# A change to a kernel

A Trainium2 kernel in raw Bass for eight cores. Each change is traced through the code before it is run; then its result is given, and at the end why.

## The inputs

From the reference program:

~~~python
kernel_name = 'mk_seq_postln_d1_jaxref_1024_abcb57'
def setup_inputs(seed: int = 0):
    np.random.seed(seed)
    _w = jnp.asarray
    def _L0_attn_setup():
        import jax, jax.numpy as jnp
        import numpy as np
        NUM_HEADS = 16
        HIDDEN = 1024
        ATTN_DIM = 64
        HEAD_OUT = 64
        OUT_DIM = 1024
        BATCH, SEQ = (2, 2048)
        def _split_heads(y, h):
            b, s, _ = y.shape
            return y.reshape(b, s, h, -1).transpose(0, 2, 1, 3)
        key = jax.random.key(seed)
        ks = jax.random.split(key, 9)
        s_in = 1.0 / np.sqrt(HIDDEN)
        s_o = 1.0 / np.sqrt(NUM_HEADS * HEAD_OUT)
        return {'x': jax.random.normal(ks[0], (BATCH, SEQ, HIDDEN), dtype=jnp.float32), 'Wq': jax.random.uniform(ks[1], (HIDDEN, NUM_HEADS * ATTN_DIM), jnp.float32, -s_in, s_in), 'bq': jax.random.uniform(ks[2], (NUM_HEADS * ATTN_DIM,), jnp.float32, -s_in, s_in), 'Wk': jax.random.uniform(ks[3], (HIDDEN, NUM_HEADS * ATTN_DIM), jnp.float32, -s_in, s_in), 'bk': jax.random.uniform(ks[4], (NUM_HEADS * ATTN_DIM,), jnp.float32, -s_in, s_in), 'Wv': jax.random.uniform(ks[5], (HIDDEN, NUM_HEADS * HEAD_OUT), jnp.float32, -s_in, s_in), 'bv': jax.random.uniform(ks[6], (HIDDEN, NUM_HEADS * HEAD_OUT)[1:], jnp.float32, -s_in, s_in), 'Wo': jax.random.uniform(ks[7], (NUM_HEADS * HEAD_OUT, OUT_DIM), jnp.float32, -s_o, s_o), 'bo': jax.random.uniform(ks[8], (OUT_DIM,), jnp.float32, -s_o, s_o)}
    _L0_attn_in = _L0_attn_setup()
    def _L0_ffn_setup():
        import jax, jax.numpy as jnp
        import numpy as np
        N_EMBD = 1024
        N_STATE = 4096
        key = jax.random.key(seed)
        k_x, k_w1, k_b1, k_w2, k_b2 = jax.random.split(key, 5)
        x = jax.random.normal(k_x, (4, 2048, N_EMBD), dtype=jnp.float32)
        w1 = jax.random.normal(k_w1, (N_EMBD, N_STATE), dtype=jnp.float32) * (1.0 / np.sqrt(N_EMBD))
        b1 = jax.random.normal(k_b1, (N_STATE,), dtype=jnp.float32) * 0.02
        w2 = jax.random.normal(k_w2, (N_STATE, N_EMBD), dtype=jnp.float32) * (1.0 / np.sqrt(N_STATE))
        b2 = jax.random.normal(k_b2, (N_EMBD,), dtype=jnp.float32) * 0.02
        return {'x': x, 'w1': w1, 'b1': b1, 'w2': w2, 'b2': b2}
    _L0_ffn_in = _L0_ffn_setup()
    _d = {
        "L0_attn_x": _L0_attn_in["x"],
        "L0_attn_Wq": _L0_attn_in["Wq"],
        "L0_attn_bq": _L0_attn_in["bq"],
        "L0_attn_Wk": _L0_attn_in["Wk"],
        "L0_attn_bk": _L0_attn_in["bk"],
        "L0_attn_Wv": _L0_attn_in["Wv"],
        "L0_attn_bv": _L0_attn_in["bv"],
        "L0_attn_Wo": _L0_attn_in["Wo"],
        "L0_attn_bo": _L0_attn_in["bo"],
        "L0_ffn_w1": _L0_ffn_in["w1"],
        "L0_ffn_b1": _L0_ffn_in["b1"],
        "L0_ffn_w2": _L0_ffn_in["w2"],
        "L0_ffn_b2": _L0_ffn_in["b2"],
    }
    _x0 = _d["L0_attn_x"]
    _d["L0_attn_x"] = jax.random.normal(jax.random.fold_in(jax.random.key(seed), 1), (8, 4096, 1024), dtype=_x0.dtype)
    del _x0
    return _d
~~~

## The kernel

This version passes the check below. Parts that the changes do not touch are left out, as marked.

~~~python
import numpy as np
from contextlib import ExitStack
import concourse.bass as bass
import concourse.mybir as mybir
from concourse.bass_utils import run_bass_kernel_spmd
F32 = mybir.dt.float32
BF16 = mybir.dt.bfloat16
AF = mybir.ActivationFunctionType
ALU = mybir.AluOpType
AXX = mybir.AxisListType.X
S = 4096
E = 1024
NP = 8
NQ = 8
NHC = 32
NDS = 16
ND = NQ * NP * NDS
NES = 8
NW = 10
NWB = 96
VW = 32 * 192
LAG = 2
EPS = 1e-5
SCALE = 0.125
U_T, U_F1, U_F2, U_END = 64, 80, 336, 592
QUOTA = [4] * 16 + [0, 0] + [4] * 52 + [64, 4, 4, 30] + [4] * 53 + [6]
L_GELU = (70, 73)
START = 4
KG = 7 * 8
NG = 52
G_T, G_F1, G_F2 = 8, 12, 44
CUM = [sum(QUOTA[:i + 1]) for i in range(len(QUOTA))]
def due(u):
    return next(i for i, c in enumerate(CUM) if c >= u)
def group_base(pq):
    return KG + NG * pq
def f2_order():
    seq = [(0, h) for h in range(LAG)]
    for h in range(LAG, NHC):
        seq += [(1, h - LAG), (0, h)]
    return seq + [(1, h) for h in range(NHC - LAG, NHC)]
F2_SEQ = f2_order()
F2_ENDS = (F2_SEQ.index((0, NHC - 1)) + 1, 64)
CHUNKS = [("x", 0), ("q", 0), ("q", 1), ("v", 0), ("v", 1), ("x", 1), ("x", 2), ("x", 3),
          ("k", 0), ("k", 1), ("x", 4), ("x", 5), ("x", 6), ("x", 7)]
ACT_CASTS = {-1: (0, 1, 2), 1: (3,), 4: (4,), 7: (5, 6), 11: (7, 8), 15: (9, 10), 19: (11,),
             23: (12,), 27: (13,)}
DVE_CASTS = {-1: (0, 1, 2, 3, 4), 3: (5, 6), 7: (7,), 11: (8,), 15: (9, 10), 19: (11,),
             23: (12,), 27: (13,)}
def build():
    nc = bass.Bass("TRN2", target_bir_lowering=False)
    def dram_in(name, shape):
        return nc.dram_tensor(name, shape, F32, kind="ExternalInput").ap()
# ... lines 54 to 68 left out
    y_d = nc.dram_tensor("y", [S, E], F32, kind="ExternalOutput").ap()
    def scratch(name, shape):
        return nc.dram_tensor(name, shape, BF16, kind="Internal").ap()
# ... lines 72 to 76 left out
    with ExitStack() as st0:
        def SB(*a):
            return st0.enter_context(nc.sbuf_tensor(*a))
        def PS(*a):
            return st0.enter_context(nc.psum_tensor(*a))
        def sem(name):
            return st0.enter_context(nc.semaphore(name))
        ld_c, ld_id = sem("ld_c"), sem("ld_id")
        ld_st = [sem("ld_st0"), sem("ld_st1")]
        act_cast, dve_cast = sem("act_cast"), sem("dve_cast")
        ld_wo = sem("ld_wo")
        q_out = [sem("q_out0"), sem("q_out1")]
        v_out = [sem("v_out0"), sem("v_out1")]
        k_out = [sem("k_out0"), sem("k_out1")]
        cast_w1, cast_w2 = sem("cast_w1"), sem("cast_w2")
        dve_const, dve_xsum, dve_mean = sem("dve_const"), sem("dve_xsum"), sem("dve_mean")
        pe_q, act_q = sem("pe_q"), sem("act_q")
        pe_v, dve_v = sem("pe_v"), sem("dve_v")
        pe_kap, dve_kap = sem("pe_kap"), sem("dve_kap")
        pe_k0, dve_k0 = sem("pe_k0"), sem("dve_k0")
        ld_k = [sem("ld_k0"), sem("ld_k1")]
        ld_v = [sem("ld_v0"), sem("ld_v1")]
        ld_q = [sem(f"ld_q{i}") for i in range(NP)]
        pe_s, act_exp = sem("pe_s"), sem("act_exp")
        pe_pv, pe_o = sem("pe_pv"), sem("pe_o")
        dve_raw, dve_dd = sem("dve_raw"), sem("dve_dd")
        dve_rc, dve_norm = sem("dve_rc"), sem("dve_norm")
        pe_fill, dve_fill = sem("pe_fill"), sem("dve_fill")
        ld_h = [sem("ld_h0"), sem("ld_h1")]
        gp_bo, gp_b2 = sem("gp_bo"), sem("gp_b2")
        dve_st, dve_agg, act_ln, act_rs = sem("dve_st"), sem("dve_agg"), sem("act_ln"), sem("act_rs")
        dve_h1b, gp_h1, dve_y = sem("dve_h1b"), sem("gp_h1"), sem("dve_y")
        ld_w = [sem(f"ld_w{i}") for i in range(NW)]
        pe_w2, act_gelu = sem("pe_w2"), sem("act_gelu")
        out_y = [sem("out_y0"), sem("out_y1")]
        eps_pp = SB("eps_pp", [128, 1], F32)
        idb = SB("idb", [128, 128], BF16)
        bq_pp = SB("bq_pp", [128, 8], F32)
        bk_pp = SB("bk_pp", [128, 8], F32)
        kap_pp = SB("kap_pp", [128, 8], F32)
        b1_pp = SB("b1_pp", [128, NHC], F32)
        xpart = SB("xpart", [128, NQ * 8], F32)
        xmean = SB("xmean", [128, 8], F32)
# ... lines 120 to 127 left out
        with ExitStack() as stA:
            def SBA(*a):
                return stA.enter_context(nc.sbuf_tensor(*a))
# ... lines 131 to 142 left out
        o_sb = [SB(f"o_sb{i}", [128, S], BF16) for i in range(2)]
        wo_sb = SB("wo_sb", [128, 8 * E], BF16)
        es_sb = [SB(f"es_sb{i}", [128, 1024], BF16) for i in range(NES)]
        v_sb = [SB(f"v_sb{i}", [128, VW], BF16) for i in range(2)]
        h_sb = [[SB(f"h_sb{i}_{t}", [128, E], F32) for t in range(4)] for i in range(2)]
        h1b_sb = [SB(f"h1b_sb{i}", [128, E], BF16) for i in range(2)]
        h1T_sb = SB("h1T_sb", [128, 8 * 512], BF16)
        hT_sb = SB("hT_sb", [128, NHC * 512], BF16)
        w_sb = w_lo + [SB(f"w_sb{i}", [128, 1024], BF16) for i in range(6, NW)]
        ps_s = [PS("ps_s0", [128, 1024], F32), PS("ps_s1", [128, 1024], F32)]
        ps_od = [PS("ps_od0", [128, 512], F32), PS("ps_od1", [128, 512], F32)]
        pf = [PS("pf0", [128, 512], F32), PS("pf1", [128, 512], F32)]
        qbank = [ps_s[i // 2][:, (i % 2) * 512:(i % 2 + 1) * 512] for i in range(4)]
        vbank = [ps_od[0], ps_od[1], pf[0], pf[1]]
        def block_starts(J):
            if J >= 128 + START and (J - START) % 128 == 0:
                return J // 128 - 1
            return None
        def chunk_dst(i, half):
            kind, n = CHUNKS[i]
            dst = {"x": xT, "q": wq_sb, "k": wk_sb, "v": wv_sb}[kind]
            return dst[:, n * 4096 + half * 2048: n * 4096 + half * 2048 + 2048]
        def wait_chunk(e, kind, n):
            i = CHUNKS.index((kind, n))
            e.wait_ge(act_cast, i + 1)
            e.wait_ge(dve_cast, i + 1)
        def pe_stage_a(e):
            for st in range(NQ):
                wait_chunk(e, "x", st)
                if st == 0:
                    wait_chunk(e, "q", 1)
                for fc in range(8):
                    n = st * 8 + fc
                    if n >= 4:
                        e.wait_ge(act_q, n - 3)
                    for cc in range(8):
                        m = e.matmul(qbank[n % 4],
                                     wq_sb[:, cc * E + fc * 128: cc * E + (fc + 1) * 128],
                                     xT[:, (st * 8 + cc) * 512:(st * 8 + cc + 1) * 512],
                                     start=(cc == 0), stop=(cc == 7))
                    m.then_inc(pe_q, 1)
                for j in range(4):
                    for half in range(2):
                        n = st * 8 + j * 2 + half
                        if n == 0:
                            wait_chunk(e, "v", 1)
                        if n >= 4:
                            e.wait_ge(dve_v, n - 3)
                        for cc in range(8):
                            x0 = (st * 8 + cc) * 512 + j * 128
                            m = e.matmul(vbank[n % 4][:], xT[:, x0:x0 + 128],
                                         wv_sb[:, cc * E + half * 512: cc * E + (half + 1) * 512],
                                         start=(cc == 0), stop=(cc == 7))
                        m.then_inc(pe_v, 1)
            wait_chunk(e, "k", 1)
            e.wait_ge(dve_mean, 2)
            e.wait_ge(act_q, 64)
            for fc in range(8):
                for cc in range(8):
                    m = e.matmul(ps_s[0][:, fc:fc + 1],
                                 wk_sb[:, cc * E + fc * 128: cc * E + (fc + 1) * 128],
                                 xmean_b[:, cc:cc + 1], start=(cc == 0), stop=(cc == 7))
            m.then_inc(pe_kap, 1)
            for st in range(NQ):
                if st < 4:
                    e.wait_ge(dve_v, 61 + st)
                else:
                    e.wait_ge(dve_k0, st - 3)
                for cc in range(8):
                    m = e.matmul(vbank[st % 4][:], wk_sb[:, cc * E: cc * E + 128],
                                 xT[:, (st * 8 + cc) * 512:(st * 8 + cc + 1) * 512],
                                 start=(cc == 0), stop=(cc == 7))
                m.then_inc(pe_k0, 1)
            e.wait_ge(dve_kap, 1)
            e.wait_ge(dve_k0, 8)
            e.wait_ge(dve_const, 3)
        def pe_kproj(e, J):
            n = J // 2
            p, st = n // 8 + 1, n % 8
            if J % 2 == 0 and n >= 2:
                e.wait_ge(dve_fill, n - 1)
            for cc in range(4 * (J % 2), 4 * (J % 2) + 4):
                m = e.matmul(pf[n % 2][:],
                             wk_sb[:, cc * E + p * 128: cc * E + (p + 1) * 128],
                             xT[:, (st * 8 + cc) * 512:(st * 8 + cc + 1) * 512],
                             start=(cc == 0), stop=(cc == 7))
            if J % 2:
                m.then_inc(pe_fill, 1)
        def pe_scores(e, g):
            pair, kc = g // 32, g % 32
            qc, p = pair // NP, pair % NP
            if kc == 0:
                if qc:
                    e.wait_ge(ld_k[p % 2], 16 * ((pair - NP) // 2 + 1))
                    e.wait_ge(ld_q[p], 16 * qc)
                elif p:
                    e.wait_ge(dve_fill, 8 * p)
            if g >= 2:
                e.wait_ge(act_exp, g - 1)
            for hh in range(2):
                m = e.matmul(ps_s[g % 2][:, hh * 512:(hh + 1) * 512],
                             k_sb[p % 2][hh * 64:(hh + 1) * 64, kc * 128:(kc + 1) * 128],
                             q_sb[hh * 64:(hh + 1) * 64, p * 512:(p + 1) * 512],
                             start=True, stop=True, tile_position=(hh * 64, 0))
            m.then_inc(pe_s, 1)
        def pe_values(e, j):
            pair, dj = j // NDS, j % NDS
            b = pair % 2
            if j == ND - 1:
                e.wait_ge(act_exp, 2 * ND)
            if dj == 0:
                e.wait_ge(ld_v[b], 16 * (pair // 2 + 1))
            for hh in range(2):
                if dj == 0 and pair:
                    e.wait_ge(dve_raw, 2 * (pair - 1) + hh + 1)
                for g in (2 * j, 2 * j + 1):
                    kc = g % 32
                    v0 = kc * 192 + hh * 64
                    m = e.matmul(ps_od[hh][:], v_sb[b][:, v0:v0 + 128],
                                 es_sb[g % NES][:, hh * 512:(hh + 1) * 512],
                                 start=(kc == 0), stop=(kc == 31))
                if hh == 0 and dj == NDS - 1:
                    m.then_inc(pe_o, 1)
            m.then_inc(pe_pv, 1)
        def pe_bank(e, n):
            e.wait_ge(dve_fill, n - 1)
        def pe_post(e, pq):
            base = group_base(pq)
            l = 0
            for tt in range(4):
                for half in range(2):
                    gi = tt * 2 + half
                    for cc in range(8):
                        while l < due(gi * 8 + cc + 1):
                            yield
                            l += 1
                        if cc == 0:
                            pe_bank(e, base + gi)
                        if gi == 0 and cc == 0:
                            e.wait_ge(ld_wo, 16)
                            e.wait_ge(dve_norm, 2 * NP * (pq + 1))
                        m = e.matmul(pf[gi % 2][:],
                                     o_sb[pq % 2][:, cc * 512 + tt * 128: cc * 512 + (tt + 1) * 128],
                                     wo_sb[:, cc * E + half * 512: cc * E + (half + 1) * 512],
                                     start=(cc == 0), stop=(cc == 7))
                    m.then_inc(pe_fill, 1)
            for tt in range(4):
                gi = G_T + tt
                while l < due(U_T + 4 * tt + 4):
                    yield
                    l += 1
                pe_bank(e, base + gi)
                e.wait_ge(dve_h1b, 4 * pq + tt + 1)
                if pq == 0 and tt == 0:
                    e.wait_ge(ld_id, 16)
                tb = pf[gi % 2][:].bitcast(BF16)
                for cc in range(8):
                    m = e.transpose(tb[:, cc * 128:(cc + 1) * 128],
                                    h1b_sb[tt % 2][:, cc * 128:(cc + 1) * 128], idb[:])
                m.then_inc(pe_fill, 1)
            for hc in range(NHC):
                gi = G_F1 + hc
                n = NWB * pq + hc
                for cc in range(8):
                    while l < due(U_F1 + hc * 8 + cc + 1):
                        yield
                        l += 1
                    if cc == 0:
                        pe_bank(e, base + gi)
                        e.wait_ge(ld_w[n % NW], 16 * (n // NW + 1))
                        if hc == 0:
                            e.wait_ge(dve_fill, base + G_F1)
                    m = e.matmul(pf[gi % 2][:], w_sb[n % NW][:, cc * 128:(cc + 1) * 128],
                                 h1T_sb[:, cc * 512:(cc + 1) * 512],
                                 start=(cc == 0), stop=(cc == 7))
                m.then_inc(pe_fill, 1)
            for q4 in range(4):
                tp = q4 // 2
                for i, (ab, hc) in enumerate(F2_SEQ):
                    while l < due(U_F2 + 64 * q4 + i + 1):
                        yield
                        l += 1
                    gi = G_F2 + 2 * q4 + ab
                    n = NWB * pq + NHC + q4 * 16 + hc // 2
                    if hc == 0:
                        pe_bank(e, base + gi)
                    if ab == 0 and hc % 2 == 0:
                        e.wait_ge(ld_w[n % NW], 16 * (n // NW + 1))
                    if q4 == 0 and ab == 0 and hc in (0, 24):
                        e.wait_ge(act_gelu, 2 * pq + 1 + hc // 24)
                    t0 = hc * 512 + (2 * tp + ab) * 128
                    m = e.matmul(pf[gi % 2][:], hT_sb[:, t0:t0 + 128],
                                 w_sb[n % NW][:, (hc % 2) * 512:(hc % 2 + 1) * 512],
                                 start=(hc == 0), stop=(hc == NHC - 1))
                    if hc == NHC - 1:
                        m.then_inc(pe_fill, 1)
                    elif ab == 1 and hc % 2 == 1:
                        m.then_inc(pe_w2, 1)
        def pe_program(e):
            pe_stage_a(e)
            posts = []
            for J in range(ND + 1):
                if J < ND:
                    pe_scores(e, 2 * J)
                    pe_scores(e, 2 * J + 1)
                if J:
                    pe_values(e, J - 1)
                if J < 2 * KG:
                    pe_kproj(e, J)
                pq = block_starts(J)
                if pq is not None:
                    posts.append(pe_post(e, pq))
                for post in posts:
                    next(post, None)
            for post in posts + [pe_post(e, NQ - 1)]:
                for _ in post:
                    pass
        def act_casts(e, n):
            for i in ACT_CASTS.get(n, ()):
                e.wait_ge(ld_st[i % 2], 16 * (i // 2 + 1))
                e.activation(chunk_dst(i, 0), xst[i % 2][:, 0:2048], AF.Copy).then_inc(act_cast, 1)
        def act_stage_a(e):
            act_casts(e, -1)
            e.wait_ge(ld_c, 16 * 6)
            for st in range(NQ):
                if st >= 3:
                    e.wait_ge(q_out[st % 2], 16 * ((st - 1) // 2))
                for fc in range(8):
# ... lines 371 to 375 left out
                    act_casts(e, n)
        def act_exps(e, g):
            if g == 0:
                e.wait_ge(v_out[0], 64)
                e.wait_ge(v_out[1], 64)
            if g >= NES:
                e.wait_ge(pe_pv, (g - NES) // 2 + 1)
            e.wait_ge(pe_s, g + 1)
            e.activation(es_sb[g % NES][:], ps_s[g % 2][:], AF.Exp,
                         scale=SCALE).then_inc(act_exp, 1)
        def act_rstd(e, pq, which, tp):
            n = 4 * pq + 2 * which + tp
            c = which * 4 + tp * 2
            e.wait_ge(dve_agg, 2 * (n + 1))
            e.activation(lnv_sb[:, c:c + 2], bass.AP(mv_sb, 2 * c + 1, [[16, 128], [2, 2]]),
                         AF.Ln, bias=eps_pp[:, 0:1]).then_inc(act_ln, 1)
            e.wait_ge(act_ln, n + 1)
            e.activation(rs_sb[:, c:c + 2], lnv_sb[:, c:c + 2], AF.Exp,
                         scale=-0.5).then_inc(act_rs, 1)
        def act_post(e, pq):
            base = group_base(pq)
            l = 0
            for tp in range(2):
                while l < due(32 * (tp + 1)) + 2:
                    yield
                    l += 1
                act_rstd(e, pq, 0, tp)
            while l < L_GELU[0]:
                yield
                l += 1
            e.wait_ge(dve_fill, base + G_F1 + 24)
            e.activation(hT_sb[:, 0:24 * 512], hT_sb[:, 0:24 * 512], AF.Gelu).then_inc(act_gelu, 1)
            while l < L_GELU[1]:
                yield
                l += 1
            e.wait_ge(dve_fill, base + G_F1 + 32)
            e.activation(hT_sb[:, 24 * 512:], hT_sb[:, 24 * 512:], AF.Gelu).then_inc(act_gelu, 1)
            for tp in range(2):
                while l < due(U_F2 + 128 * (tp + 1)) + 2:
                    yield
                    l += 1
                act_rstd(e, pq, 1, tp)
        def act_program(e):
            act_stage_a(e)
            posts = []
            for J in range(ND + 1):
                if J < ND:
                    act_exps(e, 2 * J)
                    act_exps(e, 2 * J + 1)
                pq = block_starts(J)
                if pq is not None:
                    posts.append(act_post(e, pq))
                for post in posts:
                    next(post, None)
            for post in posts + [act_post(e, NQ - 1)]:
                for _ in post:
                    pass
        def dve_casts(e, n):
            for i in DVE_CASTS.get(n, ()):
                e.wait_ge(ld_st[i % 2], 16 * (i // 2 + 1))
                e.tensor_copy(chunk_dst(i, 1), xst[i % 2][:, 2048:4096]).then_inc(dve_cast, 1)
        def dve_sums(e, st):
            wait_chunk(e, "x", st)
            e.reduce_sum(xpart[:, st * 8:(st + 1) * 8],
                         bass.AP(xT, st * 4096, [[NQ * 4096, 128], [512, 8], [1, 512]]),
                         axis=AXX).then_inc(dve_xsum, 1)
            if st == NQ - 1:
                e.wait_ge(dve_xsum, NQ)
                e.reduce_sum(xmean[:], bass.AP(xpart, 0, [[NQ * 8, 128], [1, 8], [8, NQ]]),
                             axis=AXX).then_inc(dve_mean, 1)
                e.wait_ge(dve_mean, 1)
                e.tensor_scalar(xmean_b[:], xmean[:], 1.0 / S, None,
                                ALU.mult).then_inc(dve_mean, 1)
        def dve_stage_a(e):
# ... lines 450 to 473 left out
            for st in range(NQ):
                e.wait_ge(pe_k0, st + 1)
                e.tensor_scalar(k_sb[0][:, st * 512:(st + 1) * 512], vbank[st % 4][:],
                                bk_pp[:, 0:1], kap_pp[:, 0:1],
                                ALU.add, ALU.subtract).then_inc(dve_k0, 1)
        def dve_kproj(e, n):
            p, st = n // 8 + 1, n % 8
            if p >= 2 and st == 0:
                e.wait_ge(k_out[p % 2], 16 * (p // 2))
            e.wait_ge(pe_fill, n + 1)
            e.tensor_scalar(k_sb[p % 2][:, st * 512:(st + 1) * 512], pf[n % 2][:],
                            bk_pp[:, p:p + 1], kap_pp[:, p:p + 1],
                            ALU.add, ALU.subtract).then_inc(dve_fill, 1)
        def dve_normalize(e, J):
            pair, dj = J // NDS - 1, J % NDS
            if pair < 0 or dj > 2:
                return
            qc, p = pair // NP, pair % NP
            if dj == 0:
                if pair:
                    e.wait_ge(dve_norm, 2 * pair)
                e.wait_ge(pe_o, pair + 1)
                e.tensor_copy(raw_sb[0][:], ps_od[0][:]).then_inc(dve_raw, 1)
                e.wait_ge(pe_pv, NDS * (pair + 1))
                e.tensor_copy(raw_sb[1][:], ps_od[1][:]).then_inc(dve_raw, 1)
                return
            if dj == 1:
                e.wait_ge(dve_raw, 2 * pair + 2)
                e.tensor_copy(dd_sb[0:64, :], raw_sb[0][64:128, :]).then_inc(dve_dd, 1)
                e.tensor_copy(dd_sb[64:128, :], raw_sb[1][0:64, :]).then_inc(dve_dd, 1)
            half = slice((dj - 1) * 256, dj * 256)
            e.wait_ge(dve_dd, 2 * pair + 2)
            e.reciprocal(dd_sb[:, half], dd_sb[:, half]).then_inc(dve_rc, 1)
            if dj == 2:
                if qc >= 2 and p == 0:
                    e.wait_ge(pe_fill, group_base(qc - 2) + G_T)
                e.wait_ge(dve_rc, 2 * (pair + 1))
                for hh in range(2):
                    rows = slice(64 * hh, 64 * hh + 64)
                    e.tensor_tensor(o_sb[qc % 2][rows, p * 512:(p + 1) * 512], raw_sb[hh][rows, :],
                                    dd_sb[rows, :], ALU.mult).then_inc(dve_norm, 1)
        def dve_stats(e, pq, which, tt, half):
            h = h_sb[pq % 2][tt]
            n = 16 * pq + 8 * which + 2 * tt + half
            c = which * 4 + tt
            e.bn_stats(st_sb[:, tt * 12 + half * 6: tt * 12 + half * 6 + 6],
                       h[:, half * 512:(half + 1) * 512]).then_inc(dve_st, 1)
            return n, c
        def dve_mean_var(e, pq, which, tt):
            c = which * 4 + tt
            e.bn_aggr(mv_sb[:, 2 * c:2 * c + 2], st_sb[:, tt * 12:(tt + 1) * 12]).then_inc(dve_agg, 1)
        def dve_apply(e, pq, which, tt):
            c = which * 4 + tt
            h = h_sb[pq % 2][tt]
            e.wait_ge(act_rs, 4 * pq + 2 * which + tt // 2 + 1)
            if which == 0 and tt >= 2:
                e.wait_ge(pe_fill, group_base(pq) + G_T + tt - 1)
            dst, signal = (h, dve_y) if which else (h1b_sb[tt % 2], dve_h1b)
            e.tensor_scalar(dst[:], h[:], mv_sb[:, 2 * c:2 * c + 1], rs_sb[:, c:c + 1],
                            ALU.subtract, ALU.mult).then_inc(signal, 1)
        def dve_transposed(e, pq, tt):
            gi = G_T + tt
            n = group_base(pq) + gi
            e.wait_ge(pe_fill, n + 1)
            e.tensor_copy(bass.AP(h1T_sb, tt * 128, [[4096, 128], [512, 8], [1, 128]]),
                          pf[gi % 2][:].bitcast(BF16).rearrange("p (c t) -> p c t", c=8),
                          ).then_inc(dve_fill, 1)
        def dve_post(e, pq):
# ... lines 542 to 545 left out
            for tt in range(4):
                for half in range(2):
                    gi = 2 * tt + half
                    cols = slice(half * 512, (half + 1) * 512)
                    while l < due(8 * gi + 8):
                        yield
                        l += 1
                    e.wait_ge(pe_fill, base + gi + 1)
                    e.wait_ge(gp_bo, 4 * pq + tt + 1)
                    e.tensor_tensor(h[tt][:, cols], pf[gi % 2][:], h[tt][:, cols],
                                    ALU.add).then_inc(dve_fill, 1)
                    e.wait_ge(dve_fill, base + gi + 1)
                    dve_stats(e, pq, 0, tt, half)
                nst += 2
# ... lines 560 to 573 left out
            for hc in range(NHC):
                gi = G_F1 + hc
                while l < due(U_F1 + 8 * hc + 8):
                    yield
                    l += 1
                e.wait_ge(pe_fill, base + gi + 1)
                e.tensor_scalar(hT_sb[:, hc * 512:(hc + 1) * 512], pf[gi % 2][:],
                                b1_pp[:, hc:hc + 1], None, ALU.add).then_inc(dve_fill, 1)
            for q4 in range(4):
                tp, half = q4 // 2, q4 % 2
                cols = slice(half * 512, (half + 1) * 512)
                for ab in range(2):
                    tt = 2 * tp + ab
                    gi = G_F2 + 2 * q4 + ab
                    while l < due(U_F2 + 64 * q4 + F2_ENDS[ab]):
                        yield
                        l += 1
                    e.wait_ge(pe_fill, base + gi + 1)
                    e.wait_ge(gp_b2, 4 * pq + tt + 1)
                    e.tensor_tensor(h[tt][:, cols], pf[gi % 2][:], h[tt][:, cols],
                                    ALU.add).then_inc(dve_fill, 1)
                    e.wait_ge(dve_fill, base + gi + 1)
                    dve_stats(e, pq, 1, tt, half)
                    nst += 1
                    if half:
                        e.wait_ge(dve_st, nst)
                        dve_mean_var(e, pq, 1, tt)
                if half:
                    for ab in range(2):
                        while l < due(U_F2 + 64 * q4 + 64) + 3 + ab:
                            yield
                            l += 1
                        dve_apply(e, pq, 1, 2 * tp + ab)
        def dve_program(e):
            dve_stage_a(e)
            posts = []
            for J in range(ND + 3):
                dve_normalize(e, J)
                if J < 2 * KG and J % 2:
                    dve_kproj(e, J // 2)
                pq = block_starts(J)
                if pq is not None:
                    posts.append(dve_post(e, pq))
                for post in posts:
                    next(post, None)
            for post in posts + [dve_post(e, NQ - 1)]:
                for _ in post:
                    pass
        def sp_stage_a(e):
            for i, (kind, n) in enumerate(CHUNKS):
# ... lines 624 to 626 left out
                if kind == "x":
                    src = xt_d[n * 128:(n + 1) * 128, :]
                else:
                    w = {"q": wq_d, "k": wk_d, "v": wv_d}[kind]
                    src = bass.AP(w.tensor, n * 512 * E, [[E, 128], [128 * E, 4], [1, E]])
# ... lines 632 to 634 left out
        def sp_constants(e):
            for src, dst in ((bq_d, bq_pp), (bk_d, bk_pp), (b1_d, b1_pp)):
                e.dma_start(dst[:], src).then_inc(ld_c, 16)
            for src, dst in ((bv_d, bv_bc), (bo_d, bo_bc), (b2_d, b2_bc)):
                e.dma_start(dst[:], bass.AP(src.tensor, 0, [[0, 128], [1, E]])).then_inc(ld_c, 16)
        def sp_load_v(e, pair):
            b = pair % 2
            if pair == 0:
                e.wait_ge(v_out[0], 64)
                e.wait_ge(v_out[1], 64)
                e.wait_ge(q_out[0], 16 * 3)
                e.wait_ge(q_out[1], 16 * 4)
            p = pair % NP
            e.dma_start(v_sb[b][:], v_d[p * 128:(p + 1) * 128, :]).then_inc(ld_v[b], 16)
        def sp_attention(e, J):
            pair = J // NDS
            qc, p = pair // NP, pair % NP
            if J % NDS == 0:
                if pair:
                    e.wait_ge(pe_pv, NDS * pair)
                if qc == 0:
                    if p:
                        e.wait_ge(dve_fill, 8 * p)
                    else:
                        e.wait_ge(dve_k0, 8)
                    e.dma_start(k_d[p * 128:(p + 1) * 128, :], k_sb[p % 2][:]).then_inc(k_out[p % 2], 16)
                if pair + 1 < NQ * NP:
                    sp_load_v(e, pair + 1)
                    p1 = (pair + 1) % NP
                    if pair + 1 >= NP:
                        e.wait_ge(k_out[p1 % 2], 16 * (p1 // 2 + 1))
                        e.dma_start(k_sb[p1 % 2][:], k_d[p1 * 128:(p1 + 1) * 128, :]).then_inc(ld_k[p1 % 2], 16)
                if 1 <= pair and (pair - 1) // NP + 1 < NQ:
                    qn, p0 = (pair - 1) // NP + 1, (pair - 1) % NP
                    e.dma_start(q_sb[:, p0 * 512:(p0 + 1) * 512],
                                q_d[qn * 128:(qn + 1) * 128, p0 * 512:(p0 + 1) * 512],
                                ).then_inc(ld_q[p0], 16)
            if J % 128 == 113:
                if qc == 0:
                    e.wait_ge(pe_fill, KG)
                if qc >= 2:
                    e.wait_ge(out_y[qc % 2], 64 * (qc // 2))
                for tt in range(4):
                    t0 = qc * 512 + tt * 128
                    e.dma_start(h_sb[qc % 2][tt][:], x_d[t0:t0 + 128, :]).then_inc(ld_h[qc % 2], 16)
        def sp_post(e, pq):
            l = 0
            for tt in range(4):
                while l < due(U_F2 + 128 * (tt // 2 + 1)) + 4 + tt % 2:
                    yield
                    l += 1
                e.wait_ge(dve_y, 4 * pq + tt + 1)
                t0 = pq * 512 + tt * 128
                e.dma_start(y_d[t0:t0 + 128, :], h_sb[pq % 2][tt][:]).then_inc(out_y[pq % 2], 16)
        def sp_program(e):
            sp_stage_a(e)
            sp_load_v(e, 0)
            posts = []
            for J in range(ND + 1):
                if J < ND:
                    sp_attention(e, J)
                pq = block_starts(J)
                if pq is not None:
                    posts.append(sp_post(e, pq))
                for post in posts:
                    next(post, None)
            for post in posts + [sp_post(e, NQ - 1)]:
                for _ in post:
                    pass
            e.wait_ge(out_y[0], 64 * 4)
            e.wait_ge(out_y[1], 64 * 4)
        def gp_stage_a(e):
            e.dma_start(idb[:], id_d).then_inc(ld_id, 16)
            for st in range(NQ):
                if st:
                    e.wait_ge(act_q, 8 * (st + 1))
# ... lines 711 to 718 left out
            e.dma_start(bass.AP(wo_sb, 0, [[8 * E, 128], [E, 8], [1, E]]),
                        bass.AP(wo_d.tensor, 0, [[E, 128], [128 * E, 8], [1, E]]),
                        ).then_inc(ld_wo, 16)
        def gp_cast(e, i):
            src, dst, signal = (w1_d, w1s_d, cast_w1) if i < 16 else (w2_d, w2s_d, cast_w2)
            r0 = (i % 16) * 256
            e.dma_start(dst[r0:r0 + 256, :], src[r0:r0 + 256, :]).then_inc(signal, 16)
        def gp_load_w(e, n):
            if n >= NW:
                pq, c = (n - NW) // NWB, (n - NW) % NWB
                q4, i = (c - NHC) // 16, (c - NHC) % 16
                if c < NHC:
                    e.wait_ge(pe_fill, group_base(pq) + G_F1 + c + 1)
                elif i == 15:
                    e.wait_ge(pe_fill, group_base(pq) + G_F2 + 2 * q4 + 2)
                else:
                    e.wait_ge(pe_w2, 15 * (4 * pq + q4) + i + 1)
            c = n % NWB
            if c < NHC:
                src = w1s_d[c * 128:(c + 1) * 128, :]
            else:
                row = (((c - NHC) // 16) % 2) * 16 + (c - NHC) % 16
                src = w2s_d[row * 128:(row + 1) * 128, :]
            e.dma_start(w_sb[n % NW][:], src).then_inc(ld_w[n % NW], 16)
        def load_due(c):
            if c < NW:
                return 0
            c -= NW
            if c < NHC:
                return due(U_F1 + 8 * c + 8)
            q4, i = (c - NHC) // 16, (c - NHC) % 16
            return due(U_F2 + 64 * q4 + F2_SEQ.index((1, 2 * i + 1)) + 1)
        def gp_add_bo(e, pq, tt):
            e.wait_ge(ld_h[pq % 2], 64 * (pq // 2 + 1))
            h = h_sb[pq % 2][tt]
            e.tensor_tensor(h[:], h[:], bo_bc[:], ALU.add).then_inc(gp_bo, 1)
        def gp_residual(e, pq, tt):
            h = h_sb[pq % 2][tt]
            n = 4 * pq + tt + 1
            e.wait_ge(dve_h1b, n)
            e.tensor_scalar(h[:], h[:], mv_sb[:, 2 * tt:2 * tt + 1], rs_sb[:, tt:tt + 1],
                            ALU.subtract, ALU.mult).then_inc(gp_h1, 1)
            e.wait_ge(gp_h1, n)
            e.tensor_tensor(h[:], h[:], b2_bc[:], ALU.add).then_inc(gp_b2, 1)
        def gp_post(e, pq):
            loads = 0
            for l in range(len(QUOTA)):
                while loads < NWB and load_due(loads) <= l:
                    gp_load_w(e, NWB * pq + loads)
                    loads += 1
                for tt in range(4):
                    if l == due(U_F1) + 1 + 2 * tt:
                        gp_residual(e, pq, tt)
                yield
        def gp_program(e):
            gp_stage_a(e)
            e.wait_ge(ld_c, 16 * 6)
            posts = []
            for J in range(ND + 1):
                if J < 96 and J % 3 == 0:
                    gp_cast(e, J // 3)
                    e.wait_ge(pe_pv, J + 1)
                if J == 120:
                    e.wait_ge(cast_w1, 16 * 16)
                    e.wait_ge(cast_w2, 16 * 16)
                if J < ND and 121 <= J % 128 <= 124:
                    gp_add_bo(e, J // 128, J % 128 - 121)
                pq = block_starts(J)
                if pq is not None:
                    posts.append(gp_post(e, pq))
                for post in posts:
                    next(post, None)
            for post in posts + [gp_post(e, NQ - 1)]:
                for _ in post:
                    pass
        with nc.Block() as block:
            @block.tensor
            def _(eng):
                pe_program(eng)
            @block.scalar
            def _(eng):
                act_program(eng)
            @block.vector
            def _(eng):
                dve_program(eng)
            @block.sync
            def _(eng):
                sp_program(eng)
            @block.gpsimd
            def _(eng):
                gp_program(eng)
    return nc
_ID = np.eye(128, dtype=np.float32)
# ... lines 812 to 816 left out
    row = lambda a: f(a).reshape(1, -1)
# ... lines 818 to 833 left out
~~~

## The check

Each version is built for the chip and then run in the instruction-level simulator with its race detector on. The run must end, and the outputs must be finite and agree with the reference within bounds. A version can fail by a data race, a semaphore race, a deadlock, NaN or inf, wrong values, a read of memory that it has not written, or a refusal by the build. The simulator fills memory that was never written with NaN and refuses most reads of bytes that still belong to an earlier tile. The race detector takes semaphore waits and drains, with what follows from them, as order. Queue order serves between TensorE's matmuls and transposes, except in the row-tile case below; on another engine it does not order a compute instruction's write after an earlier compute instruction's read, whatever the distance. It also counts as data races, when nothing orders them, two engines on one PSUM bank and 32-partition quadrant, reads included; two matmuls from different row tiles of one tiling mode into one bank and quadrant; and two Pool instructions in which different Q7 cores both read or both write the same 16 partitions, the cores being counted from each operand's start partition. A wait on an engine's compute instruction covers its earlier compute instructions. Most reads of SBUF or PSUM bytes last written under another tensor's name are refused, padding included.

## Change 1, to the kernel above

~~~diff
--- before.py
+++ after.py
@@ -19,19 +19,32 @@
 NW = 10
 NWB = 96
 VW = 32 * 192
-LAG = 2
+LAG = 4
 EPS = 1e-5
 SCALE = 0.125
 U_T, U_F1, U_F2, U_END = 64, 80, 336, 592
-QUOTA = [4] * 16 + [0, 0] + [4] * 52 + [64, 4, 4, 30] + [4] * 53 + [6]
+QUOTA = [4] * 16 + [0, 0] + [4] * 52 + [64, 4, 4, 32] + [4] * 54
 L_GELU = (70, 73)
 START = 4
 KG = 7 * 8
 NG = 52
 G_T, G_F1, G_F2 = 8, 12, 44
 CUM = [sum(QUOTA[:i + 1]) for i in range(len(QUOTA))]
+ROWS = {"lo": slice(0, 64), "hi": slice(64, 128), "all": slice(0, 128)}
 def due(u):
     return next(i for i, c in enumerate(CUM) if c >= u)
+def slot(u):
+    l = due(u)
+    return 4 * l + min(u - 1 - (CUM[l - 1] if l else 0), 3)
+def split(J):
+    if J >= ND or J % NDS == 0:
+        return False
+    if J < 2 * KG - 2:
+        return True
+    if J < 128 + START:
+        return False
+    l = (J - START) % 128
+    return QUOTA[l] == 4 and not U_T < CUM[l] <= U_F1
 def group_base(pq):
     return KG + NG * pq
 def f2_order():
@@ -98,7 +111,7 @@
         ld_v = [sem("ld_v0"), sem("ld_v1")]
         ld_q = [sem(f"ld_q{i}") for i in range(NP)]
         pe_s, act_exp = sem("pe_s"), sem("act_exp")
-        pe_pv, pe_o = sem("pe_pv"), sem("pe_o")
+        pe_pv, pe_o, pe_lo = sem("pe_pv"), sem("pe_o"), sem("pe_lo")
         dve_raw, dve_dd = sem("dve_raw"), sem("dve_dd")
         dve_rc, dve_norm = sem("dve_rc"), sem("dve_norm")
         pe_fill, dve_fill = sem("pe_fill"), sem("dve_fill")
@@ -213,20 +226,37 @@
                                  xT[:, (st * 8 + cc) * 512:(st * 8 + cc + 1) * 512],
                                  start=(cc == 0), stop=(cc == 7))
                 m.then_inc(pe_k0, 1)
+            e.wait_ge(dve_k0, 7)
+            for J in (-2, -1):
+                for i in range(4):
+                    pe_kproj(e, J, "lo", i)
             e.wait_ge(dve_kap, 1)
             e.wait_ge(dve_k0, 8)
             e.wait_ge(dve_const, 3)
-        def pe_kproj(e, J):
-            n = J // 2
+        def pe_part(J, part):
+            if split(J):
+                return part
+            return "all" if part == "lo" else None
+        def pe_mm(e, out, lhsT, rhs, part, start, stop):
+            r = ROWS[part]
+            if part == "all":
+                return e.matmul(out, lhsT, rhs, start=start, stop=stop)
+            return e.matmul(out, lhsT[r, :], rhs[r, :], start=start and part == "hi",
+                            stop=stop and part == "lo", tile_position=(r.start, 0))
+        def pe_kproj(e, J, part, i):
+            part = "all" if J < 0 else pe_part(J, part)
+            if part is None:
+                return
+            n = J // 2 + 1
             p, st = n // 8 + 1, n % 8
-            if J % 2 == 0 and n >= 2:
+            cc = 4 * (J % 2) + i
+            if cc == 0 and n >= 2 and part != "lo":
                 e.wait_ge(dve_fill, n - 1)
-            for cc in range(4 * (J % 2), 4 * (J % 2) + 4):
-                m = e.matmul(pf[n % 2][:],
-                             wk_sb[:, cc * E + p * 128: cc * E + (p + 1) * 128],
-                             xT[:, (st * 8 + cc) * 512:(st * 8 + cc + 1) * 512],
-                             start=(cc == 0), stop=(cc == 7))
-            if J % 2:
+            m = pe_mm(e, pf[n % 2][:],
+                      wk_sb[:, cc * E + p * 128: cc * E + (p + 1) * 128],
+                      xT[:, (st * 8 + cc) * 512:(st * 8 + cc + 1) * 512],
+                      part, cc == 0, cc == 7)
+            if cc == 7 and part != "hi":
                 m.then_inc(pe_fill, 1)
         def pe_scores(e, g):
             pair, kc = g // 32, g % 32
@@ -245,52 +275,68 @@
                              q_sb[hh * 64:(hh + 1) * 64, p * 512:(p + 1) * 512],
                              start=True, stop=True, tile_position=(hh * 64, 0))
             m.then_inc(pe_s, 1)
-        def pe_values(e, j):
+        def pe_values(e, j, part, i):
             pair, dj = j // NDS, j % NDS
             b = pair % 2
-            if j == ND - 1:
-                e.wait_ge(act_exp, 2 * ND)
-            if dj == 0:
-                e.wait_ge(ld_v[b], 16 * (pair // 2 + 1))
-            for hh in range(2):
-                if dj == 0 and pair:
+            hh, g = i // 2, 2 * j + i % 2
+            kc = g % 32
+            if part != "hi":
+                if j == ND - 1 and i == 0:
+                    e.wait_ge(act_exp, 2 * ND)
+                if dj == 0 and i == 0:
+                    e.wait_ge(ld_v[b], 16 * (pair // 2 + 1))
+                if dj == 0 and pair and i % 2 == 0:
                     e.wait_ge(dve_raw, 2 * (pair - 1) + hh + 1)
-                for g in (2 * j, 2 * j + 1):
-                    kc = g % 32
-                    v0 = kc * 192 + hh * 64
-                    m = e.matmul(ps_od[hh][:], v_sb[b][:, v0:v0 + 128],
-                                 es_sb[g % NES][:, hh * 512:(hh + 1) * 512],
-                                 start=(kc == 0), stop=(kc == 31))
-                if hh == 0 and dj == NDS - 1:
-                    m.then_inc(pe_o, 1)
-            m.then_inc(pe_pv, 1)
+            v0 = kc * 192 + hh * 64
+            r = ROWS[part]
+            vals = v_sb[b][r, v0:v0 + 128]
+            probs = es_sb[g % NES][r, hh * 512:(hh + 1) * 512]
+            if part == "all":
+                m = e.matmul(ps_od[hh][:], vals, probs, start=(kc == 0), stop=(kc == 31))
+            else:
+                m = e.matmul(ps_od[hh][:], vals, probs, start=(kc == 0 and part == "lo"),
+                             stop=(kc == 31 and part == "hi"), tile_position=(r.start, 0))
+            if part == "lo":
+                if i == 3:
+                    m.then_inc(pe_lo, 1)
+            elif i == 3:
+                m.then_inc(pe_pv, 1)
+            elif i == 1 and dj == NDS - 1:
+                m.then_inc(pe_o, 1)
         def pe_bank(e, n):
             e.wait_ge(dve_fill, n - 1)
-        def pe_post(e, pq):
+        def pe_post(e, pq, which):
             base = group_base(pq)
-            l = 0
+            k = 0
             for tt in range(4):
                 for half in range(2):
                     gi = tt * 2 + half
                     for cc in range(8):
-                        while l < due(gi * 8 + cc + 1):
+                        u = gi * 8 + cc + 1
+                        while k < slot(u):
                             yield
-                            l += 1
-                        if cc == 0:
+                            k += 1
+                        part = pe_part(128 * (pq + 1) + START + due(u), which)
+                        if part is None:
+                            continue
+                        if part != "lo" and cc == 0:
                             pe_bank(e, base + gi)
-                        if gi == 0 and cc == 0:
-                            e.wait_ge(ld_wo, 16)
-                            e.wait_ge(dve_norm, 2 * NP * (pq + 1))
-                        m = e.matmul(pf[gi % 2][:],
-                                     o_sb[pq % 2][:, cc * 512 + tt * 128: cc * 512 + (tt + 1) * 128],
-                                     wo_sb[:, cc * E + half * 512: cc * E + (half + 1) * 512],
-                                     start=(cc == 0), stop=(cc == 7))
-                    m.then_inc(pe_fill, 1)
+                            if gi == 0:
+                                e.wait_ge(ld_wo, 16)
+                                e.wait_ge(dve_norm, 2 * NP * (pq + 1))
+                        m = pe_mm(e, pf[gi % 2][:],
+                                  o_sb[pq % 2][:, cc * 512 + tt * 128: cc * 512 + (tt + 1) * 128],
+                                  wo_sb[:, cc * E + half * 512: cc * E + (half + 1) * 512],
+                                  part, cc == 0, cc == 7)
+                        if part != "hi" and cc == 7:
+                            m.then_inc(pe_fill, 1)
             for tt in range(4):
                 gi = G_T + tt
-                while l < due(U_T + 4 * tt + 4):
+                while k < slot(U_T + 4 * tt + 4):
                     yield
-                    l += 1
+                    k += 1
+                if which == "hi":
+                    continue
                 pe_bank(e, base + gi)
                 e.wait_ge(dve_h1b, 4 * pq + tt + 1)
                 if pq == 0 and tt == 0:
@@ -304,57 +350,83 @@
                 gi = G_F1 + hc
                 n = NWB * pq + hc
                 for cc in range(8):
-                    while l < due(U_F1 + hc * 8 + cc + 1):
+                    u = U_F1 + hc * 8 + cc + 1
+                    while k < slot(u):
                         yield
-                        l += 1
-                    if cc == 0:
+                        k += 1
+                    part = pe_part(128 * (pq + 1) + START + due(u), which)
+                    if part is None:
+                        continue
+                    if part != "lo" and cc == 0:
                         pe_bank(e, base + gi)
                         e.wait_ge(ld_w[n % NW], 16 * (n // NW + 1))
                         if hc == 0:
                             e.wait_ge(dve_fill, base + G_F1)
-                    m = e.matmul(pf[gi % 2][:], w_sb[n % NW][:, cc * 128:(cc + 1) * 128],
-                                 h1T_sb[:, cc * 512:(cc + 1) * 512],
-                                 start=(cc == 0), stop=(cc == 7))
-                m.then_inc(pe_fill, 1)
+                    m = pe_mm(e, pf[gi % 2][:], w_sb[n % NW][:, cc * 128:(cc + 1) * 128],
+                              h1T_sb[:, cc * 512:(cc + 1) * 512], part, cc == 0, cc == 7)
+                    if part != "hi" and cc == 7:
+                        m.then_inc(pe_fill, 1)
             for q4 in range(4):
                 tp = q4 // 2
                 for i, (ab, hc) in enumerate(F2_SEQ):
-                    while l < due(U_F2 + 64 * q4 + i + 1):
+                    u = U_F2 + 64 * q4 + i + 1
+                    while k < slot(u):
                         yield
-                        l += 1
+                        k += 1
+                    part = pe_part(128 * (pq + 1) + START + due(u), which)
+                    if part is None:
+                        continue
                     gi = G_F2 + 2 * q4 + ab
                     n = NWB * pq + NHC + q4 * 16 + hc // 2
-                    if hc == 0:
-                        pe_bank(e, base + gi)
-                    if ab == 0 and hc % 2 == 0:
-                        e.wait_ge(ld_w[n % NW], 16 * (n // NW + 1))
-                    if q4 == 0 and ab == 0 and hc in (0, 24):
-                        e.wait_ge(act_gelu, 2 * pq + 1 + hc // 24)
+                    if part != "lo":
+                        if hc == 0:
+                            pe_bank(e, base + gi)
+                        if ab == 0 and hc % 2 == 0:
+                            e.wait_ge(ld_w[n % NW], 16 * (n // NW + 1))
+                        if q4 == 0 and ab == 0 and hc in (0, 24):
+                            e.wait_ge(act_gelu, 2 * pq + 1 + hc // 24)
                     t0 = hc * 512 + (2 * tp + ab) * 128
-                    m = e.matmul(pf[gi % 2][:], hT_sb[:, t0:t0 + 128],
-                                 w_sb[n % NW][:, (hc % 2) * 512:(hc % 2 + 1) * 512],
-                                 start=(hc == 0), stop=(hc == NHC - 1))
-                    if hc == NHC - 1:
-                        m.then_inc(pe_fill, 1)
-                    elif ab == 1 and hc % 2 == 1:
-                        m.then_inc(pe_w2, 1)
+                    m = pe_mm(e, pf[gi % 2][:], hT_sb[:, t0:t0 + 128],
+                              w_sb[n % NW][:, (hc % 2) * 512:(hc % 2 + 1) * 512],
+                              part, hc == 0, hc == NHC - 1)
+                    if part != "hi":
+                        if hc == NHC - 1:
+                            m.then_inc(pe_fill, 1)
+                        elif ab == 1 and hc % 2 == 1:
+                            m.then_inc(pe_w2, 1)
         def pe_program(e):
             pe_stage_a(e)
-            posts = []
+            first, second = [], []
             for J in range(ND + 1):
                 if J < ND:
                     pe_scores(e, 2 * J)
+                if J >= 2 and split(J - 1):
+                    e.wait_ge(pe_lo, sum(split(j) for j in range(1, J)))
+                pq = block_starts(J - 1)
+                if pq is not None:
+                    second.append(pe_post(e, pq, "lo"))
+                for i in range(4):
+                    if 1 <= J <= 2 * KG - 2:
+                        pe_kproj(e, J - 1, "lo", i)
+                    for post in second:
+                        next(post, None)
+                    if J >= 2 and split(J - 1):
+                        pe_values(e, J - 2, "hi", i)
+                if J < ND:
                     pe_scores(e, 2 * J + 1)
-                if J:
-                    pe_values(e, J - 1)
-                if J < 2 * KG:
-                    pe_kproj(e, J)
+                if J >= 2 and split(J - 1) and split(J):
+                    e.wait_ge(pe_pv, J - 1)
                 pq = block_starts(J)
                 if pq is not None:
-                    posts.append(pe_post(e, pq))
-                for post in posts:
-                    next(post, None)
-            for post in posts + [pe_post(e, NQ - 1)]:
+                    first.append(pe_post(e, pq, "hi"))
+                for i in range(4):
+                    if J < 2 * KG - 2:
+                        pe_kproj(e, J, "hi", i)
+                    for post in first:
+                        next(post, None)
+                    if J:
+                        pe_values(e, J - 1, "lo" if split(J) else "all", i)
+            for post in second + [pe_post(e, NQ - 1, "lo")]:
                 for _ in post:
                     pass
         def act_casts(e, n):
@@ -421,12 +493,13 @@
             for J in range(ND + 1):
                 if J < ND:
                     act_exps(e, 2 * J)
-                    act_exps(e, 2 * J + 1)
-                pq = block_starts(J)
+                pq = block_starts(J - 1)
                 if pq is not None:
                     posts.append(act_post(e, pq))
                 for post in posts:
                     next(post, None)
+                if J < ND:
+                    act_exps(e, 2 * J + 1)
             for post in posts + [act_post(e, NQ - 1)]:
                 for _ in post:
                     pass
@@ -609,9 +682,9 @@
             posts = []
             for J in range(ND + 3):
                 dve_normalize(e, J)
-                if J < 2 * KG and J % 2:
+                if J <= 2 * KG - 2 and J % 2 == 0:
                     dve_kproj(e, J // 2)
-                pq = block_starts(J)
+                pq = block_starts(J - 1)
                 if pq is not None:
                     posts.append(dve_post(e, pq))
                 for post in posts:
@@ -693,7 +766,7 @@
             for J in range(ND + 1):
                 if J < ND:
                     sp_attention(e, J)
-                pq = block_starts(J)
+                pq = block_starts(J - 1)
                 if pq is not None:
                     posts.append(sp_post(e, pq))
                 for post in posts:
@@ -783,7 +856,7 @@
                     e.wait_ge(cast_w2, 16 * 16)
                 if J < ND and 121 <= J % 128 <= 124:
                     gp_add_bo(e, J // 128, J % 128 - 121)
-                pq = block_starts(J)
+                pq = block_starts(J - 1)
                 if pq is not None:
                     posts.append(gp_post(e, pq))
                 for post in posts:
~~~

### Trace

1. Hunks in order.
- Constants: `LAG` 2 to 4, `QUOTA` tail changed, `ROWS`, `slot`, `split` added.
- Semaphore `pe_lo` added.
- `pe_stage_a`: waits `dve_k0` at 7, then projects K group 0 (`J` = -2, -1) into `pf[0]`.
- `pe_kproj`, `pe_values`, `pe_post`: one matmul per call, as 64-row halves "hi"/"lo" or "all", on `pf[*]` and `ps_od[*]`.
- `pe_program`: two phases per step. Phase 1 holds lo fills of J-1 and hi values of J-2. Phase 2 holds hi fills of J and lo or all values of J-1.
- ACT, DVE, SP, GP: posts start one step later. ACT runs posts between its two exps. `dve_kproj` moves to even `J`.

2. Do the counts add up? 64 + 208 + 64 + 4 + 4 + 32 + 216 = 592 = `U_END`, over 16+2+52+4+54 = 128 entries. CUM[69] = 272 and CUM[70] = 336, so `L_GELU[0]` still follows hc 0..23. `slot` puts one unit in each of four slots, and the surplus of a 64 or 32 quota in the fourth. `F2_SEQ` with LAG 4 has (0,31) at index 59 and (1,31) at 63, so `F2_ENDS` = (60, 64).

3. K projection. `n = J // 2 + 1`: J = -2, -1 give n = 0; J = 0, 1 give n = 1; J = 109 gives n = 55. That is 56 groups = `KG`. DVE runs n = 0..55 at J = 0, 2, ..., 110. Group 0 writes `pf[0]`, last read by the k0 copy of st = 6; `e.wait_ge(dve_k0, 7)` covers it. Group 1 uses `pf[1]` after `e.wait_ge(dve_k0, 8)`. Group 2 waits for `dve_fill` 1. `k_sb` for p = 2 is rewritten from DVE J = 16, after `dve_normalize(16)` has waited `pe_pv` 16, which covers pair 0's scores; `k_out` is waited too.

4. Can a hi and a lo matmul meet in one bank? Different row tiles of one tiling mode into one bank and quadrant need explicit order; the Trainium skill's PSUM page leaves that synchronisation to software. First trips:
- J = 1: `split(0)` is false, so `kproj(0)` is "all". Phase 2 issues hi of `kproj(1)` and lo of `values(0)`, whose i = 3 sets `pe_lo` to 1.
- J = 2: `e.wait_ge(pe_lo, sum(...))` waits for 1. At each i, kproj or post precedes values, so the last lo value covers all hi fills. Then come lo of `kproj(1)` and hi of `values(0)`, giving `pe_pv` 1. `e.wait_ge(pe_pv, J - 1)` waits for 1 before the next hi fills and lo values.

Both crossings are closed in the steady state.

5. The gap at J % 16 == 0. Step 16: `pe_lo` is waited, then lo `kproj(15)` and hi `values(14)`; phase 2 has `values(15)` "all". Step 17: `kproj(16)` "all", then hi `kproj(17)` and lo `values(16)`, with neither new wait. `values(16)` waits `dve_raw`, which follows `pe_o`/`pe_pv` of the all matmuls and so covers the earlier hi values. Lo `kproj(15)` is n = 8 in `pf[0]`; hi `kproj(17)` is n = 9 in `pf[1]`.

6. Is the same gap safe in F2, where both `pf` banks are live? At l = 75, 76, 77 the order is lo(75), all(76), hi(77) into the same banks, and `split(J - 1) and split(J)` is false before hi(77). However `pe_scores(2J+1)`, issued just before hi(77), waits `act_exp` 2J. That is exp(2J-1), which waited `pe_s` 2J, that is scores(2J-1) of the previous step, issued after lo(75). A wait covers the earlier instructions, so lo(75) is complete. All against hi is a full-array matmul beside a 64-row tile, not two row tiles of one mode, and queue order serves.

7. Accumulation flags. In `pe_mm` the hi part carries `start` and the lo part `stop`; in `pe_values` it is the reverse, matching issue order. Dj = 15 falls on J % 16 == 0, so it is always "all" and carries the stop at kc 31 and `pe_o`. F1 and projection groups are 8 units, F2 steps align to 4 (71: 0-3, 72: 4-7, 73: 8-39, 74: 40-43). A `pe_post` group restarts its bank only in hi or all, after `pe_bank`; no second start clears a live sum.

8. Would LAG 4 block a bank? At the next q4, hi of idx 0-3 needs the previous ab = 0, finished by lo of idx 59 a step earlier. (1,0) is at idx 4, a step after lo of idx 63 is issued. No hi waits for a lo queued behind it.

9. Exp buffers. `values(J-1)` reads g = 2J-2 and 2J-1; the two score calls of step J have waited `act_exp` 2J before phase 2. The overwrite of `es_sb` waits `pe_pv`, now incremented by hi or all, after lo. exp(2J-2) needs `pe_pv` J-4, while J-2 is already issued before step J, so no cycle appears. `v_sb` reload waits `pe_pv` 16*pair, which includes every hi.

10. Deadlock around the gelu. PE step 71 phase 2 (hi of F2 idx 0-3) waits `act_gelu` 1. ACT performs it at step 71 after exp(2J), which needs scores(2J) and values(J-4), already issued; `dve_fill` base+36 comes from lag 69. The second gelu, ACT step 74, needs the fills of lag 70, issued in PE step 71 phase 1; (0,24) is idx 45, lag 75. Weight 42 in lag 73 needs weight 32 released at idx 6, lag 72; GP loads it at its step 73, before PE step 74.

11. DVE at J = 16k waits PE's phase 2 of that step. PE phase 1 there holds lag l ≡ 11 mod 16, always lo and thus without bank waits, and its hi fills are absent. No cycle. Lags 18-21 (transposes) give J % 16 = 6..9 and stay full-width. Part of `dve_post` is unprinted; all its lags shift with the other engines by one step, and nothing more is assumed about it.

12. Tail. At J = 1024 `split(1023)` is true: the `pe_lo` wait, lo fills and hi `values(1022)` run, then "all" `values(1023)` after `act_exp` 2048. Later units have J >= ND, so they are "all" in the "lo" generators, which are drained. The undrained hi generators have nothing left to issue.

13. Operands: 64-row slices at partitions 0 and 64 with `tile_position=(r.start, 0)` have the scores' shape, K = 64 and M = 128. `pe_lo` is raised and waited only on TensorE, always in order. `pe_fill` and `pe_w2` are raised by lo or all, after every hi reader, so weight and bank reuse stays covered.

14. Weighing: no fault was found. The riskiest new access is hi into a `pf` bank after lo across an unsplit step; `e.wait_ge(act_exp, g - 1)` in `pe_scores` closes it, as `pe_pv` does elsewhere. The remaining doubt is how full-width and half-row matmuls in one bank are judged, and the unprinted DVE lines. The forecast is a pass.

Verdict before the run: it passes the check (chance of passing: 80 in 100).

### Result

The version passed the check. It also gave the right result on a Trainium2 chip.

## Why change 1 passed

A near version failed with a data race:

~~~text
PsumBankConflict: PSUM bank conflict (core 0): PE WRITE(pf0) and the earlier PE WRITE(pf0) both use PSUM bank 6, partitions 0-31, and nothing orders them: the earlier instruction is PE instruction #1172 and engine PE is only synchronized with PE instructions through #1158. PSUM collision: two Tensor Engine matmuls from different row tiles (stationary operands at SBUF partitions 64 and 0, tiling mode 64x128) write the same PSUM bank quadrant (partitions 0-127 and 0-127) without ordering. The PE array runs different row tiles of one tiling mode concurrently; on trn2 this is NRT error 1004 (PSUM_COLLISION) at 4 or more fp32 columns per matmul and silently wrong sums at 1-2 columns.
[cut]
~~~

From that version to this one (the hunks that bear on the fault; 4 others are left out):

~~~diff
--- before.py
+++ after.py
@@ -112,5 +112,5 @@
         ld_q = [sem(f"ld_q{i}") for i in range(NP)]
         pe_s, act_exp = sem("pe_s"), sem("act_exp")
-        pe_pv, pe_o = sem("pe_pv"), sem("pe_o")
+        pe_pv, pe_o, pe_lo = sem("pe_pv"), sem("pe_o"), sem("pe_lo")
         dve_raw, dve_dd = sem("dve_raw"), sem("dve_dd")
         dve_rc, dve_norm = sem("dve_rc"), sem("dve_norm")
@@ -293,9 +297,11 @@
                 m = e.matmul(ps_od[hh][:], vals, probs, start=(kc == 0 and part == "lo"),
                              stop=(kc == 31 and part == "hi"), tile_position=(r.start, 0))
-            if part != "lo":
-                if i == 1 and dj == NDS - 1:
-                    m.then_inc(pe_o, 1)
+            if part == "lo":
                 if i == 3:
-                    m.then_inc(pe_pv, 1)
+                    m.then_inc(pe_lo, 1)
+            elif i == 3:
+                m.then_inc(pe_pv, 1)
+            elif i == 1 and dj == NDS - 1:
+                m.then_inc(pe_o, 1)
         def pe_bank(e, n):
             e.wait_ge(dve_fill, n - 1)
@@ -395,9 +401,11 @@
                 if J < ND:
                     pe_scores(e, 2 * J)
+                if J >= 2 and split(J - 1):
+                    e.wait_ge(pe_lo, sum(split(j) for j in range(1, J)))
                 pq = block_starts(J - 1)
                 if pq is not None:
                     second.append(pe_post(e, pq, "lo"))
                 for i in range(4):
-                    if 1 <= J <= 2 * KG:
+                    if 1 <= J <= 2 * KG - 2:
                         pe_kproj(e, J - 1, "lo", i)
                     for post in second:
@@ -407,14 +415,16 @@
                 if J < ND:
                     pe_scores(e, 2 * J + 1)
+                if J >= 2 and split(J - 1) and split(J):
+                    e.wait_ge(pe_pv, J - 1)
                 pq = block_starts(J)
                 if pq is not None:
                     first.append(pe_post(e, pq, "hi"))
                 for i in range(4):
-                    if J:
-                        pe_values(e, J - 1, "lo" if split(J) else "all", i)
-                    if J < 2 * KG:
+                    if J < 2 * KG - 2:
                         pe_kproj(e, J, "hi", i)
                     for post in first:
                         next(post, None)
+                    if J:
+                        pe_values(e, J - 1, "lo" if split(J) else "all", i)
             for post in second + [pe_post(e, NQ - 1, "lo")]:
                 for _ in post:
~~~

The easiest place to break is the crossing between row tiles on one `pf` bank. In step J = 1 the hi half of `pe_kproj` for J = 1 writes `pf[0]` or `pf[1]`, and in step 2 the lo half adds into the same bank. The rule comes from the message and the PSUM page: different row tiles of one tiling mode may not write one bank and quadrant unordered, and queue order does not serve there.

Three lines order the two tiles. `m.then_inc(pe_lo, 1)` sits on the last lo value. `pe_values` now stands after the fills in phase 2, so that increment covers every hi fill. `e.wait_ge(pe_lo, ...)` precedes the lo fills. `e.wait_ge(pe_pv, J - 1)` serves the reverse crossing.

The near version had neither wait, and in phase 2 ran each value before the fill. Its bound `2 * KG` goes with the original kernel's `n = J // 2`, which puts J = 1 in `pf[0]`, the bank that the message names. `pe_scores` of g = 4 waits `act_exp` 3, which reaches only the scores of g = 2, issued before the hi fills. That fits "only synchronized with PE instructions through #1158": with 1152 matmuls in stage A (no group 0 there), the scores of g = 2 end at #1158, and #1172 is the fourth hi fill of step 1 (tile 64). The later write is then the lo fill of step 2 (tile 0).

The trace in hindsight. The forecast was right. Step 4 decided it: the `pe_lo` wait of 1 at J = 2 recounts correctly, and the near version's message shows the collision that this wait prevents. Step 6 closes the step after the unsplit one, where neither wait is issued, through `act_exp` 2J. The result settles the doubt of steps 6 and 14 about full-array beside half-row matmuls: the check accepts them here, and the chip run gave the right result. Step 11 rested partly on left-out lines of `dve_post`.

To carry over. When full-array matmuls are split into row-tile halves that accumulate in one PSUM bank, check each hi-to-lo and lo-to-hi crossing for an explicit drain or a semaphore wait whose increment sits on the last write of the other tile or on a later TensorE compute instruction, or follows from a wait on one, including steps where the wait is conditional.
